# A change to a kernel

A Trainium2 kernel in raw Bass. Each change is traced through the code before it is run; then its result is given, and at the end why.

## The inputs

From the reference program:

~~~python
kernel_name = 'mk_flamingo_gated_d1_seqx_r8_8a0301'
~~~

The reference program's inputs, by name, type and shape:

~~~text
x: float32 [128, 64, 128]
ctx_1024: float32 [128, 64, 128]
g_xattn: float32 [1]
g_ffn: float32 [1]
L0_xattn_W_q: float32 [128, 128]
L0_xattn_b_q: float32 [128]
L0_xattn_W_k: float32 [128, 128]
L0_xattn_b_k: float32 [128]
L0_xattn_W_v: float32 [128, 128]
L0_xattn_b_v: float32 [128]
L0_xattn_W_o: float32 [128, 128]
L0_xattn_b_o: float32 [128]
L0_ffn_w_red: float32 [128, 16]
L0_ffn_wg: float32 [8, 16]
L0_ffn_W1: float32 [8, 128, 256]
L0_ffn_b1: float32 [8, 256]
L0_ffn_W2: float32 [8, 256, 128]
L0_ffn_b2: float32 [8, 128]
~~~

## The kernel

This version passes the check below. Parts that the changes do not touch are left out, as marked.

~~~python
from contextlib import ExitStack
import concourse.bass as bass
from concourse import mybir
ALU = mybir.AluOpType
ACT = mybir.ActivationFunctionType
F32 = mybir.dt.float32
BF16 = mybir.dt.bfloat16
U32 = mybir.dt.uint32
I32 = mybir.dt.int32
AX_X = mybir.AxisListType.X
P = 128
D = 128
H = 16
# ... lines 14 to 16 left out
N = B * S
CU = 4
CT = CU * P
NC = N // CT
NU = N // P
RT = 4
HI = H // RT
EPS = 1e-5
ISC = float(DK) ** -0.5
NE = 8
# ... lines 27 to 36 left out
LAG1, LAG2, LAGV, LAGO = 4, 10, 11, 12
# ... lines 38 to 42 left out
SLOTS = NU + LAGO
# ... lines 44 to 50 left out
def gated_block(nc, x, ctx_in, g_xattn, g_ffn, W_q, b_q, W_k, b_k, W_v, b_v, W_o, b_o, w_red, wg, W1, b1, W2, b2, out):
    es = ExitStack()
    with es:
        def sb(name, shape, dt=F32):
            return es.enter_context(nc.sbuf_tensor(name, shape, dt))
        def pb(name, shape, dt=F32):
            return es.enter_context(nc.psum_tensor(name, shape, dt))
        def sem(name):
            return es.enter_context(nc.semaphore(name))
# ... lines 60 to 64 left out
        ident = sb("ident", [P, P])
# ... lines 66 to 98 left out
        XR = sb("XR", [P, NU, RW])
        X = XR[:, :, 0:D]
# ... lines 101 to 109 left out
        cT, xwT = sb("cT", [P, CT]), sb("xwT", [P, P])
# ... lines 111 to 114 left out
        Kd = [sb(f"Kd{i}", [P, HI, CT], BF16) for i in range(2)]
        Qd = [sb(f"Qd{i}", [P, 2, CT]) for i in range(3)]
        V = [sb(f"V{i}", [P, CU, H, 32]) for i in range(3)]
        mx = [sb(f"mx{i}", [P, RT, P // RT]) for i in range(2)]
        mS = [sb(f"mS{i}", [P, P], BF16) for i in range(2)]
        MD = [sb(f"MD{i}", [P, 2, P], BF16) for i in range(2)]
        PT = [sb(f"PT{i}", [P, H, S]) for i in range(2)]
        TV = sb("TV", [P, 2 * CU, 32])
        rec = sb("rec", [P, 2 * CU, 2])
        NV = sb("NV", [P, 2 * CU, 2, DK])
        OT = [sb(f"OT{i}", [P, P]) for i in range(2)]
        rank, ebase = sb("rank", [P, NE]), sb("ebase", [P, NE])
        base = [sb(f"base{i}", [P, NE]) for i in range(len(GROUPS))]
        oh = sb("oh", [P, NU, NE], BF16)
        pos = sb("pos", [P, NU], U32)
        gn = max(b - a for a, b in GROUPS)
        ex, ey, ky = (sb(n, [P, gn, NE]) for n in ("ex", "ey", "ky"))
        col = sb("col", [P, 6, gn])
        blank = sb("blank", [P, RW])
        eid, row = sb("eid", [P, NT], I32), sb("row", [P, NT], I32)
        tile_i, tile_no = sb("tile_i", [P, T1], I32), sb("tile_no", [P, T1])
        cmpt = sb("cmpt", [P, T1, NE])
        rowf, rsum = sb("rowf", [P, T1]), sb("rsum", [P, T1])
        tl = sb("tl", [P, 10, NE])
        ti = sb("ti", [P, 2, NE], I32)
        edge = sb("edge", [P, NE + 1])
        bpos = sb("bpos", [P, NE], I32)
        rr = [sb(f"rr{i}", [P, RW]) for i in range(NB)]
        fo = [sb(f"fo{i}", [P, D]) for i in range(NB)]
        fx = [sb(f"fx{i}", [P, D]) for i in range(2)]
        fxT = [sb(f"fxT{i}", [P, P]) for i in range(2)]
        w1s = [sb(f"w1s{i}", [P, HID]) for i in range(2)]
# ... lines 147 to 153 stand in the diff
        we_in, bp_out, bs_in, w1_in, w1_ok = (sem(n) for n in ("we_in", "bp_out", "bs_in", "w1_in", "w1_ok"))
        ident_ok, const_ok, zero_v, zero_p = sem("ident_ok"), sem("const_ok"), sem("zero_v"), sem("zero_p")
        pstep, one_ok = sem("pstep"), sem("one_ok")
        hsel_ok, vden_ok, perm_ok, brow_ok, bvb_ok, sel_ok = (sem(n) for n in ("hsel_ok", "vden_ok", "perm_ok", "brow_ok", "bvb_ok", "sel_ok"))
        bcol_ps, b16_ok, tg_ok, bvo_ps, tgbo_ok = (sem(n) for n in ("bcol_ps", "b16_ok", "tg_ok", "bvo_ps", "tgbo_ok"))
        nrm_ok, wgn_ok, wgn_ps, wsum_ok, wgT_ok, wc_ps, wc_ok = (
            sem(n) for n in ("nrm_ok", "wgn_ok", "wgn_ps", "wsum_ok", "wgT_ok", "wc_ps", "wc_ok"))
        bhl_ok = sem("bhl_ok")
        chain = sem("chain")
        st_ok, mv_ok, ve_ok, rstd_ok, xn_ok, xb_ok = (
            sem(n) for n in ("st_ok", "mv_ok", "ve_ok", "rstd_ok", "xn_ok", "xb_ok"))
        xT_ps, cT_ps, xT_sb, cT_sb = (sem(n) for n in ("xT_ps", "cT_ps", "xT_sb", "cT_sb"))
        q_ps, k_ps, v_ps = (sem(n) for n in ("q_ps", "k_ps", "v_ps"))
        qb_ok, qf_ok, kb_ok, kT_ok, v_ok = (sem(n) for n in ("qb_ok", "qf_ok", "kb_ok", "kT_ok", "v_ok"))
        kd_in = [sem(f"kd_in{i}") for i in range(2)]
# ... lines 169 to 175 stand in the diff
            sem(n) for n in ("gsq_ok", "gve_ok", "g_pay", "xw_ps", "xwT_ok", "xwt_ps", "lgx_ok"))
        wt_ps, wt_ok, woc_ps, wox_ok, std_ok, peak_ok, lead_ok = (
            sem(n) for n in ("wt_ps", "wt_ok", "woc_ps", "wox_ok", "std_ok", "peak_ok", "lead_ok"))
        diff_ok, ex_ok, oh_ok, cnt_ps, cnt_rd, pos_ok, gate_ok = (
            sem(n) for n in ("diff_ok", "ex_ok", "oh_ok", "cnt_ps", "cnt_rd", "pos_ok", "gate_ok"))
        rec_out, rec_late, fill_out, blank_out = (sem(n) for n in ("rec_out", "rec_late", "fill_out", "blank_out"))
        eid_ok, row_ok, bpos_ok = sem("eid_ok"), sem("row_ok"), sem("bpos_ok")
        r_in = [sem(f"r_in{i}") for i in range(NB)]
        scat = [sem(f"scat{i}") for i in range(NB)]
        f_xn, f_tr, f_xT, f_h, f_w, f_gT, f_o, f_out = (
            sem(n) for n in ("f_xn", "f_tr", "f_xT", "f_h", "f_w", "f_gT", "f_o", "f_out"))
        NQK, NWI, NWE = 4, 9, 1 + NE
        def pv_turn(k):
            return k - LAGV + 1
        def block_of(t, b):
            return slice(32 * t, 32 * t + 32), slice(S * b, S * b + S)
        def tokens(n, b):
            u = n % CU
            return slice(P * u + S * b, P * u + S * b + S)
        peak_at, lead_at, pick_at, count_at, place_at, gate_at = (
            {route_slots(g)[i]: g for g in range(LAST)} for i in range(6))
        gate_done_at = {k + (g < LAST - 1): g for k, g in gate_at.items()}
        sends = {8: (0, 4), 9: (3, 1), 10: (3, 1), 11: (3, 1), 12: (3, 1), 13: (3, 1), 14: (3, 1), 15: (8, 0), 16: (4, 4),
                 17: (4, 4), 18: (1, 7)}
        last_count = m0[:, 2 * P:2 * P + (GROUPS[LAST][1] - GROUPS[LAST][0] + 1) * NE]
        def first_of_four(i):
            return (i if i < T1 else i - T1) % 4 == 0
        def four(i):
            return range(i, min(i + 4, T1 if i < T1 else NT))
        block = es.enter_context(nc.Block())
        @block.sync
        def _(sp):
# ... lines 208 to 246 left out
            def next_loads(s):
                if s + 2 < NC:
                    sp.wait_ge(cT_ps, s + 1)
                    load_c(s + 2)
                if s + 3 < NC:
# ... lines 252 to 254 left out
            for s in range(NC):
# ... lines 256 to 260 left out
                else:
                    sp.wait_ge(s1_ps, CU * (s - 1))
                for i in range(HI):
                    sp.dma_start(Kd[s % 2][i::HI, i, :], kb[i::HI, :]).then_inc(kd_in[s % 2], 16)
# ... lines 265 to 267 left out
                else:
                    sp.wait_ge(s2_ps, CU * (s - 2))
                for i in range(HI):
                    sp.dma_start(Qd[s % 3][i::HI, i // 2, :], Qf[i::HI, :]).then_inc(qd_in[s % 3], 16)
# ... lines 272 to 296 left out
            sp.wait_ge(rec_late, 16 * (NU - EARLY))
# ... lines 298 to 303 left out
        def _(pool):
            nc.gpsimd.memset(one[:, :], 1.0).then_inc(one_ok, 1)
            nc.gpsimd.memset(mhalf[:, :], -0.5)
            nc.gpsimd.memset(ident[:, :], 0.0).then_inc(pstep, 1)
            pool.wait_ge(pstep, 1)
            nc.gpsimd.affine_select(out=ident[:, :], in_=ident[:, :], compare_op=ALU.not_equal, fill=1.0, base=0,
                                    pattern=[[-1, P]], channel_multiplier=1).then_inc(ident_ok, 1)
            def deviation(c):
# ... lines 312 to 318 left out
                if c >= 3:
                    pool.wait_ge(lgx_ok, c - 2)
# ... lines 321 to 366 left out
            def constants():
# ... lines 368 to 377 left out
                nc.gpsimd.iota(pos[:, :].bitcast(I32), pattern=[[P, NU]], base=0, channel_multiplier=1).then_inc(pstep, 1)
# ... lines 379 to 387 left out
            def spread(c):
                pool.wait_ge(mS_ok, c + 1)
                if c == 0:
                    pool.wait_ge(imask_ok, 1)
                if c >= 2:
                    pool.wait_ge(s2_ps, CU * (c - 1))
                nc.gpsimd.tensor_tensor(MD[c % 2][:, :, :],
                                        mS[c % 2][:, :].rearrange("p (o t) -> p o t", o=1).to_broadcast([P, 2, P]),
                                        imask[:, :].rearrange("p (i o) -> p i o", o=1).to_broadcast([P, 2, P]),
                                        ALU.mult).then_inc(md_ok, 1)
            sent = 0
            for s in range(NC + 4):
                if 2 <= s < NC + 2:
# ... lines 401 to 404 left out
                if 2 <= s + 1 < NC:
# ... lines 406 to 423 left out
        def _(act):
# ... lines 425 to 429 left out
            nc.scalar.activation(warm[:, :], one[:, :], ACT.Copy)
            act.wait_ge(qk_in, 16 * NQK)
            def permuted(w, wp):
                nc.scalar.activation(wp[:, :].rearrange("p (t d i) -> p t d i", t=RT, d=DK),
                                     w[:, :].rearrange("p (t i d) -> p t d i", t=RT, d=DK), ACT.Copy).then_inc(perm_ok, 1)
            def permuted_biases():
                for i in range(2):
                    b_ = nc.scalar.activation(browp[:, i, :].rearrange("o (t d i) -> o t d i", t=RT, d=DK),
                                              brow[:, i, :].rearrange("o (t i d) -> o t d i", t=RT, d=DK), ACT.Copy)
                b_.then_inc(brow_ok, 1)
            permuted(wk, wkp)
            def bias_columns():
                act.wait_ge(bcol_ps, 1)
                nc.scalar.mul(b16[:, 0:1], m2[:, 0:1], ISC)
                nc.scalar.activation(b16[:, 1:2], m2[:, 1:2], ACT.Copy).then_inc(b16_ok, 1)
                act.wait_ge(b16_ok, 1)
                act.wait_ge(par_ok, 1)
                nc.scalar.activation(bkp[:, :], par[:, :], ACT.Copy, scale=b16[:, 1:2]).then_inc(bkp_ok, 1)
                act.wait_ge(bkp_ok, 1)
            def gate_exp(g):
                m = GROUPS[g][1] - GROUPS[g][0]
                act.wait_ge(diff_ok, g + 1)
                nc.scalar.activation(ey[:, 0:m, :], ex[:, 0:m, :], ACT.Exp).then_inc(ex_ok, 1)
            def gate_tanh(g):
                m = GROUPS[g][1] - GROUPS[g][0]
                act.wait_ge(diff_ok, g + 1)
                nc.scalar.activation(ey[:, 0:m, :], ex[:, 0:m, :], ACT.Tanh, scale=0.5).then_inc(ex_ok, 1)
            def squares(n):
# ... lines 458 to 463 left out
                nc.scalar.activation(dev2[:, :], X[:, n, :], ACT.Square, bias=XR[:, n, R_MEAN:R_MEAN + 1], scale=-1.0,
                                     accum_out=gsq[c % 2][:, u:u + 1]).then_inc(gsq_ok, 1)
            def reduced_weights():
                act.wait_ge(wgn_ps, 1)
                nc.scalar.activation(wredT[:, :], m2[0:GD, 0:P], ACT.Copy, accum_out=wmean[:, 0:1]).then_inc(wsum_ok, 1)
                act.wait_ge(wsum_ok, 1)
                nc.scalar.mul(wmean[:, 1:2], wmean[:, 0:1], -1.0 / D).then_inc(wsum_ok, 1)
                nc.scalar.activation(wgT[:, :], m2[0:GD, P:P + NE], ACT.Copy).then_inc(wgT_ok, 1)
                act.wait_ge(wsum_ok, 2)
                nc.scalar.activation(wredT[:, :], m2[0:GD, 0:P], ACT.Identity, bias=wmean[:, 1:2]).then_inc(wgT_ok, 1)
            def gate_weights_end():
                act.wait_ge(wc_ps, 1)
                nc.scalar.activation(wc[:, 0:NE], m2[:, 0:NE], ACT.Copy).then_inc(wc_ok, 1)
            def turned_weights():
                act.wait_ge(wt_ps, 1)
                nc.scalar.activation(wt[:, :, :].rearrange("p a c -> p (a c)"), pv[:, P:3 * P], ACT.Copy).then_inc(wt_ok, 1)
            def output_logits():
                act.wait_ge(woc_ps, 1)
                nc.scalar.activation(clog[:, :], pv[:, NX:2 * NX], ACT.Copy)
                nc.scalar.activation(wox[:, D:DX], pv[:, 0:NX], ACT.Copy).then_inc(wox_ok, 1)
            def turned_context(s):
                act.wait_ge(cT_ps, s + 1)
                if s >= 1:
                    act.wait_ge(v_ps, s)
                nc.scalar.activation(cT[:, :], m1[:, :], ACT.Copy).then_inc(cT_sb, 1)
            def keys(s):
                act.wait_ge(k_ps, s + 1)
                if s >= 1:
                    act.wait_ge(kd_in[(s - 1) % 2], 16 * HI * ((s - 1) // 2 + 1))
                nc.scalar.activation(kb[:, :], m1[:, :], ACT.Identity, bias=b16[:, 1:2]).then_inc(kb_ok, 1)
            def keys_turned(s):
                if s >= 3:
                    act.wait_ge(s2_ps, CU * (s - 2))
                for p in range(2):
                    i = nc.scalar.activation(kT[s % 3][:, :, :, p, :], m1[:, :].rearrange("r (u b k) -> r u b k", u=CU, b=2),
                                             ACT.Identity, bias=bkp[:, p:p + 1], scale=par[:, p:p + 1])
                i.then_inc(kT_ok, 1)
            def f_turned(k):
                act.wait_ge(f_tr, k + 1)
                if k >= 2:
                    act.wait_ge(f_h, k - 1)
                nc.scalar.activation(fxT[k % 2][:, :], sc[:, k % 2, 0:P], ACT.Copy).then_inc(f_xT, 1)
            def f_gelu(i):
                act.wait_ge(f_h, i + 1)
                if i >= 2:
                    act.wait_ge(f_o, i - 1)
                nc.scalar.activation(fgT[i % 2][:, :, :].rearrange("p m t -> p (m t)"), sc[:, 2 + i % 2, 0:HID],
                                     ACT.Gelu).then_inc(f_gT, 1)
            for k in range(SLOTS):
                s, j = k // CU, k % CU
# ... lines 514 to 528 stand in the diff
                    permuted_biases()
                    bias_columns()
                    keys(0)
                if j == 0 and s < NC:
                    act.wait_ge(xT_ps, s + 1)
                    if s >= 2:
                        act.wait_ge(xw_ps, s - 1)
                    nc.scalar.activation(xT[s % 2][:, :], m0[:, :], ACT.Copy).then_inc(xT_sb, 1)
                if k == 0:
                    keys_turned(0)
                    act.wait_ge(w_in, 16 * NWI)
                    nc.scalar.activation(tg[:, :], gx[:, :], ACT.Tanh)
                    nc.scalar.activation(tgf[:, :], gf[:, :], ACT.Tanh).then_inc(tg_ok, 1)
                if j == 0 and 1 <= s < NC:
                    turned_context(s)
                if j == 1 and 1 <= s < NC:
                    keys(s)
                    keys_turned(s)
                if j == 2 and s < NC:
                    act.wait_ge(q_ps, s + 1)
                    if s >= 2:
                        act.wait_ge(s1_ps, CU * (s - 1))
                    nc.scalar.activation(qb[s % 2][:, :], m0[:, :], ACT.Identity, bias=b16[:, 0:1], scale=ISC).then_inc(qb_ok, 1)
                    if s >= 1:
                        act.wait_ge(qd_in[(s - 1) % 3], 16 * HI * ((s - 1) // 3 + 1))
                    nc.scalar.activation(Qf[:, :], m0[:, :], ACT.Identity, bias=b16[:, 0:1], scale=ISC).then_inc(qf_ok, 1)
                if j == 3 and s < NC:
                    act.wait_ge(v_ps, s + 1)
                    if s < 3:
                        act.wait_ge(zero_p, s + 1)
                    else:
                        act.wait_ge(pv_ps, pv_turn(CU * (s - 3) + CU - 1 + LAGV))
                    for p in range(2):
                        r = slice(S * p, S * p + S)
# ... lines 563 to 578 stand in the diff
                    turned_weights()
                if k == 10:
                    output_logits()
                if k - LAGO - 1 >= 0:
                    squares(k - LAGO - 1)
                if k in gate_at:
                    gate_exp(gate_at[k])
                if k == SLOTS - 3:
                    nc.scalar.activation(warm[:, :], one[:, :], ACT.Gelu)
                if k >= SLOTS - 2:
                    f_turned(k - SLOTS + 2)
                if k == SLOTS - 1:
                    f_gelu(0)
            for k in range(2, NT + 1):
                if k < NT:
                    f_turned(k)
                if k == 2:
                    squares(NU - 1)
                f_gelu(k - 1)
                if k == 7:
                    gate_tanh(LAST)
        @block.vector
        def _(dve):
            vc = [0]
            def link(i):
                vc[0] += 1
                i.then_inc(chain, 1)
                dve.wait_ge(chain, vc[0])
            link(nc.vector.memset(hsel[:, :], 0.0))
# ... lines 608 to 611 left out
            nc.vector.tensor_reduce(par[:, :], ident[:, :].rearrange("p (a l) -> p l a", l=2), AX_X, ALU.add).then_inc(par_ok, 1)
            nc.vector.memset(mx[0][:, :, :], 0.0)
            nc.vector.memset(mx[1][:, :, :], 0.0)
# ... lines 615 to 660 left out
            nc.vector.tensor_reduce(nrm[:, 0:1], wg2[:, :], AX_X, ALU.add).then_inc(nrm_ok, 1)
            nc.vector.memset(Qd[1][:, :, :], 0.0).then_inc(zero_v, 1)
            norm(1)
            def bias_row():
                dve.wait_ge(bvo_ps, 1)
                link(nc.vector.tensor_tensor(tgbo[:, :], m2[:, 128:128 + D], bo[:, :], ALU.add))
                dve.wait_ge(tg_ok, 1)
                link(nc.vector.tensor_scalar(tgbo[:, :], tgbo[:, :], tg[:, 0:1], None, ALU.mult))
                link(nc.vector.tensor_reduce(bmean[:, 0:1], tgbo[:, :], AX_X, ALU.add))
                nc.vector.tensor_scalar_mul(bmean[:, 1:2], bmean[:, 0:1], 1.0 / D).then_inc(tgbo_ok, 1)
            def make_masks():
                with nc.allow_low_precision("zeros and ones"):
                    nc.vector.tensor_reduce(imask[:, :], ident[:, :].rearrange("p (a i l) -> p i a l", i=2, l=2),
                                            mybir.AxisListType.XY, ALU.add).then_inc(imask_ok, 1)
                link(nc.vector.tensor_reduce(usum[:, :].rearrange("p (a o) -> p a o", o=1),
                                             ident[:, :].rearrange("p (t a i) -> p a t i", t=RT, i=HI),
                                             mybir.AxisListType.XY, ALU.add))
                dve.wait_ge(par_ok, 1)
                link(nc.vector.tensor_tensor(upar[:, :, :], usum[:, 0:CU].rearrange("p (u o) -> p u o", o=1).to_broadcast([P, CU, 2]),
                                             par[:, :].rearrange("p (o l) -> p o l", o=1).to_broadcast([P, CU, 2]), ALU.mult))
                nc.vector.tensor_copy(usel[:, :, :, :].rearrange("p u l k -> p (u l) k"),
                                      upar[:, :, :].rearrange("p u (l o) -> p (u l) o", o=1).to_broadcast([P, 2 * CU, S])
                                      ).then_inc(sel_ok, 1)
            def v_sums(i):
                dve.wait_ge(hsel_ok, 1)
                dve.wait_ge(zero_p, i + 1)
                nc.vector.tensor_copy(V[i][:, :, :, 2 * DK:2 * DK + 2].rearrange("p u h r -> p (u h) r"),
                                      hsel[:, :].rearrange("p (o l) -> p o l", o=1).to_broadcast([P, CU * H, 2])
                                      ).then_inc(vden_ok, 1)
            def gate_weights():
                dve.wait_ge(nrm_ok, 2)
                link(nc.vector.tensor_scalar_max(nrm[:, 2:3], nrm[:, 1:2], 1e-4))
                link(nc.vector.reciprocal(nrm[:, 0:1], nrm[:, 2:3]))
# ... lines 694 to 703 stand in the diff
                dve.wait_ge(we_in, 16)
                link(nc.vector.tensor_copy(bhl[:, 0, :], bw[:, :]))
                link(nc.vector.tensor_tensor(br[:, 0, :], bw[:, :], bhl[:, 0, :], ALU.subtract))
                link(nc.vector.tensor_copy(bhl[:, 1, :], br[:, 0, :]))
                link(nc.vector.tensor_tensor(br[:, 1, :], br[:, 0, :], bhl[:, 1, :], ALU.subtract))
                nc.vector.tensor_copy(bhl[:, 2, :], br[:, 1, :]).then_inc(bhl_ok, 1)
            def wide(ap, m):
                return ap.rearrange("p (u o) -> p u o", o=1).to_broadcast([P, m, NE])
            def per_expert(ap, m):
                return ap.rearrange("p (o e) -> p o e", o=1).to_broadcast([P, m, NE])
            def route_peak(g):
                f, l = GROUPS[g]
                m = l - f
                e_, c_ = ex[:, 0:m, :], col[:, :, 0:m]
                dve.wait_ge(x1_ok, l)
                link(nc.vector.tensor_tensor(e_, XR[:, f:l, D:D + NE], per_expert(clog[:, 0:NE], m), ALU.add))
                nc.vector.tensor_reduce(c_[:, 0], e_, AX_X, ALU.max).then_inc(peak_ok, 1)
            def route_lead(g):
                m = GROUPS[g][1] - GROUPS[g][0]
                e_, k_, c_ = ex[:, 0:m, :], ky[:, 0:m, :], col[:, :, 0:m]
                dve.wait_ge(peak_ok, g + 1)
                link(nc.vector.tensor_tensor(e_, e_, wide(c_[:, 0], m), ALU.subtract))
                nc.vector.scalar_tensor_tensor(out=k_, in0=e_, scalar=0.0, in1=per_expert(rank[:, :], m), op0=ALU.is_equal,
                                               op1=ALU.mult).then_inc(lead_ok, 1)
            def route_pick(g):
                f, l = GROUPS[g]
                m = l - f
                k_, c_ = ky[:, 0:m, :], col[:, :, 0:m]
                dve.wait_ge(lead_ok, g + 1)
                link(nc.vector.tensor_reduce(c_[:, 1], k_, AX_X, ALU.max))
# ... lines 734 to 741 left out
            def route_place(g):
# ... lines 743 to 747 left out
                with nc.allow_low_precision("whole numbers"):
                    nc.vector.tensor_reduce(pos[:, f:l], k_, AX_X, ALU.add).then_inc(pos_ok, 1)
                dve.wait_ge(g_pay, l // CU)
                nc.vector.tensor_tensor(e_, e_, XR[:, f:l, R_RSTD:R_RSTD + 1].to_broadcast([P, m, NE]), ALU.mult).then_inc(diff_ok, 1)
            def route_gate(g):
# ... lines 753 to 761 left out
                link(nc.vector.tensor_reduce(c_[:, 3], ey[:, 0:m, :], AX_X, ALU.add))
# ... lines 763 to 774 left out
            def tile_experts(first, count, ends):
# ... lines 776 to 779 left out
                link(nc.vector.tensor_reduce(rsum[:, 0:count], cm, AX_X, ALU.add))
                nc.vector.tensor_scalar_min(eid[:, first:first + count], rsum[:, 0:count], float(NE - 1)).then_inc(eid_ok, 1)
            def tile_rows(first, count, jumps, shift):
# ... lines 783 to 787 left out
                link(nc.vector.tensor_reduce(rsum[:, 0:count], cm, AX_X, ALU.add))
# ... lines 789 to 827 left out
                    tile_experts(T1, T2, tl[:, 8, :])
                if part == 6:
                    tile_rows(T1, T2, tl[:, 9, :], tl[:, 4, 0:1])
            def f_norm(i):
                q, p = i % NB, i % 2
                dve.wait_ge(r_in[q], 16 * (i // NB) + 16)
                if i >= 2:
                    dve.wait_ge(f_tr, i - 1)
                nc.vector.tensor_scalar(fx[p][:, 0:D - 1], rr[q][:, 0:D - 1], rr[q][:, R_MEAN:R_MEAN + 1], rr[q][:, R_RSTD:R_RSTD + 1],
                                        ALU.subtract, ALU.mult).then_inc(f_xn, 1)
            e_of = {}
            def f_weights(i):
                if first_of_four(i):
                    dve.wait_ge(eid_ok, 1 if i < T1 else 2)
                    e_of.update(zip(four(i), nc.values_load_multi_w_load_instructions(
                        eid[0:1, four(i).start:four(i).stop], (mybir.EngineType.DVE,), min_val=0, max_val=NE - 1,
                        skip_runtime_bounds_check_because="a count of experts, cut at the last one")[1]))
                if i == 0:
                    dve.wait_ge(bs_in, 32)
                if i >= 2:
                    dve.wait_ge(f_h, i - 1)
                nc.vector.tensor_copy(w1s[i % 2][:, :], w1[:, bass.ds(e_of.pop(i), 1), :].rearrange("p o h -> p (o h)")
                                      ).then_inc(f_w, 1)
            for k in range(SLOTS):
                s, j = k // CU, k % CU
                n = k - LAG1
                if 0 <= n < NU:
                    c, u = n // CU, n % CU
# ... lines 856 to 869 stand in the diff
                    dve.wait_ge(xb_ok, n // CU + 1)
                    dve.wait_ge(lgx_ok, n // CU + 1)
                    nc.vector.scalar_tensor_tensor(out=XR[:, n, 0:DX], in0=pv[:, 2 * P:2 * P + DX], scalar=tg[:, 0:1], in1=XR[:, n, 0:DX],
                                                   op0=ALU.mult, op1=ALU.add).then_inc(x1_ok, 1)
                n = k - LAGV
                if 0 <= n < NU:
                    dve.wait_ge(tv_ok, n + 1)
                    nc.vector.reciprocal(rec[:, :, :], TV[:, :, 2 * DK:2 * DK + 2]).then_inc(rec_ok, 1)
                if 2 * CU <= k + 6 < NU:
                    stat_sum(k + 6)
                if 0 <= n < NU:
                    dve.wait_ge(rec_ok, n + 1)
                    nc.vector.tensor_tensor(NV[:, :, :, :], TV[:, :, 0:2 * DK].rearrange("p a (l d) -> p a l d", l=2),
                                            rec[:, :, :].rearrange("p a (l o) -> p a l o", o=1).to_broadcast([P, 2 * CU, 2, DK]),
                                            ALU.mult).then_inc(nv_ok, 1)
                if 2 * CU <= k + 7 < NU:
                    stat(k + 7)
# ... lines 887 to 894 stand in the diff
                if k == 2:
                    bias_row()
                if 5 <= k < 7:
                    i = nc.vector.memset(Qd[2][:, k - 5, :], 0.0)
                    if k == 6:
                        i.then_inc(zero_v, 1)
                if k == 10:
                    split_biases()
                if k in (3, 4, 7):
                    v_sums((3, 4, 7).index(k))
                if k in gate_done_at:
                    route_gate(gate_done_at[k])
                if k in peak_at:
                    route_peak(peak_at[k])
                if k in lead_at:
                    route_lead(lead_at[k])
                if k in pick_at:
                    route_pick(pick_at[k])
                if k in count_at:
                    route_count(count_at[k], m0)
                if k in place_at:
                    route_place(place_at[k])
                listed = route_slots(LISTED)[3]
                for part, at in enumerate((listed, listed + 1, listed + 5, listed + 6, listed + 7)):
                    if k == at:
                        whole_tiles(part)
                if k in (SLOTS - 4, SLOTS - 3):
                    f_weights(k - SLOTS + 4)
                if k >= SLOTS - 3:
                    f_norm(k - SLOTS + 3)
            def f_end(i):
# ... lines 926 to 929 left out
                nc.vector.scalar_tensor_tensor(out=fo[q][:, :], in0=(m0, m1)[i % 2][:, 0:D], scalar=rr[q][:, R_GATE:R_GATE + 1],
# ... lines 931 to 951 left out
        def _(pe):
            def setup_attention():
                pe.wait_ge(brow_ok, 1)
                pe.wait_ge(pstep, 1)
                for g in range(2):
                    i = nc.tensor.matmul(m2[:, g:g + 1], browp[0:1, g, :], one[0:1, 0:1], start=True, stop=True)
                i.then_inc(bcol_ps, 1)
            def setup_out():
                pe.wait_ge(bvb_ok, 1)
                pe.wait_ge(b16_ok, 1)
                nc.tensor.matmul(m2[:, 128:128 + D], bvb[:, :], wox[:, 0:D], start=True, stop=True).then_inc(bvo_ps, 1)
            def setup_gate():
                pe.wait_ge(w_in, 16 * NWI)
                pe.wait_ge(tgbo_ok, 1)
                nc.tensor.transpose(m2[0:GD, 0:P], wred[:, :], ident[:, :])
                pe.wait_ge(wgn_ok, 1)
                nc.tensor.transpose(m2[0:GD, P:P + NE], wgn[:, :], ident[0:NE, 0:NE]).then_inc(wgn_ps, 1)
            def setup_turn():
                nc.tensor.transpose(pv[:, P:2 * P], wox[:, 0:D], ident[:, :])
                nc.tensor.transpose(pv[:, 2 * P:3 * P], tgbo[:, :], ident[:, :]).then_inc(wt_ps, 1)
            def setup_logits():
                pe.wait_ge(wt_ok, 1)
                pe.wait_ge(wc_ok, 1)
                for a in range(2):
                    i = nc.tensor.matmul(pv[:, NX * a:NX * a + NX], wt[:, a, :], wc[:, 0:NX], start=True, stop=True,
                                         skip_group_check=True)
                i.then_inc(woc_ps, 1)
            def setup_gate_end():
                pe.wait_ge(wgT_ok, 2)
                nc.tensor.matmul(m2[:, 0:NE], wredT[:, :], wgT[:, :], start=True, stop=True).then_inc(wc_ps, 1)
            def scores2(n):
                c, u = n // CU, n % CU
                for t in range(RT):
                    r = slice(32 * t, 32 * t + 32)
                    nc.tensor.matmul(sc[:, t, 256:512].rearrange("p (b i q) -> p i b q", b=2, i=2),
                                     usel[r, u, :, :].rearrange("r l k -> r (l k)"),
                                     MD[c % 2][r, :, :].rearrange("r i (b q) -> r i b q", b=2),
                                     start=True, stop=False, skip_group_check=True)
                for b in range(2):
                    for t in range(RT):
                        r = slice(32 * t, 32 * t + 32)
                        m = nc.tensor.matmul(sc[:, t, 256 + P * b:256 + P * b + P].rearrange("p (i q) -> p i q", i=2),
# ... lines 994 to 1009 stand in the diff
                    if n % CU == 0:
                        pe.wait_ge(qb_ok, c + 1)
# ... lines 1012 to 1020 stand in the diff
                        pe.wait_ge(md_ok, c + 1)
                        pe.wait_ge(kT_ok, c + 1)
                        pe.wait_ge(qd_in[c % 3], 16 * HI * (c // 3 + 1))
                    if n == 0:
                        pe.wait_ge(sel_ok, 1)
# ... lines 1026 to 1032 stand in the diff
                m = l - f
                pe.wait_ge(oh_ok, g + 1)
                nc.tensor.matmul(o[:, 0:m * NE], tri[:, :], oh[:, f:l, :].rearrange("p u e -> p (u e)"), start=True, stop=False,
                                 skip_group_check=True)
                for u in range(m):
                    i = nc.tensor.matmul(o[:, (u + 1) * NE:(m + 1) * NE].rearrange("p (w e) -> p w e", e=NE), ones[:, :],
                                         oh[:, f + u:f + u + 1, :].to_broadcast([P, m - u, NE]), start=False, stop=(u == m - 1),
                                         skip_group_check=True)
                i.then_inc(cnt_ps, 1)
            def values(k):
                n, no = k - LAGV, k - LAGO
                if k == LAGV:
                    pe.wait_ge(vden_ok, 3)
                    pe.wait_ge(wox_ok, 1)
                if no >= 1:
                    pe.wait_ge(x1_ok, min(no, NU))
                last = None
                if 0 <= n < NU:
                    c, u = n // CU, n % CU
                    pe.wait_ge(pt_ok, n + 1)
                    if u == 0:
                        pe.wait_ge(v_ok, c + 1)
                    if n >= 1:
                        pe.wait_ge(tv_ok, n)
                    vf = V[c % 3][:, :, :, :].rearrange("p u h r -> p (u h r)")
                    for i in range(2):
                        for b in range(2):
                            for t in range(RT):
                                at = 32 * (H * u + 8 * b + 2 * t + i)
                                last = nc.tensor.matmul(
                                    pv[32 * t:32 * t + 32, P * b:P * b + P].rearrange("p (h i q) -> p i h q", h=2, i=2)[:, i],
                                    vf[:, at:at + 32], PT[n % 2][:, HI * t + 2 * b + i, :].rearrange("p (h q) -> p h q", h=2),
                                    start=True, stop=True, skip_group_check=True)
                if 0 <= no < NU:
                    pe.wait_ge(ot_ok, no + 1)
                    last = nc.tensor.matmul(pv[:, 2 * P:2 * P + DX], OT[no % 2][:, :], wox[:, :], start=True, stop=True,
                                            skip_group_check=True)
                if last is not None:
                    last.then_inc(pv_ps, 1)
            def x_logits(c):
                pe.wait_ge(xT_sb, c + 1)
# ... lines 1074 to 1079 stand in the diff
                i.then_inc(xw_ps, 1)
            def context(s):
                pe.wait_ge(c_in[s % 2], 16 * (s // 2 + 1))
                if s >= 1:
                    pe.wait_ge(v_ok, s)
                for u in range(CU):
                    i = nc.tensor.transpose(m1[:, P * u:P * u + P], C[s % 2][:, u, :], ident[:, :])
                i.then_inc(cT_ps, 1)
            def keys(s):
                pe.wait_ge(cT_sb, s + 1)
                if s == 0:
                    pe.wait_ge(perm_ok, 1)
                nc.tensor.matmul(m1[:, :], wkp[:, :], cT[:, :], start=True, stop=True).then_inc(k_ps, 1)
            def f_rows(k):
                pe.wait_ge(f_xn, k + 1)
                nc.tensor.transpose(sc[:, k % 2, 0:P], fx[k % 2][:, :], ident[:, :]).then_inc(f_tr, 1)
            def f_hidden(k):
                p = k % 2
                pe.wait_ge(f_xT, k + 1)
                pe.wait_ge(f_w, k + 1)
                for m in range(HH):
                    i = nc.tensor.matmul(sc[:, 2 + p, P * m:P * m + P],
                                         w1s[p][:, P * m:P * m + P],
                                         fxT[p][:, :], start=True, stop=True, skip_group_check=True)
                i.then_inc(f_h, 1)
# ... lines 1105 to 1110 stand in the diff
                    f_hidden(0)
                    f_rows(1)
                values(k)
                if k == SLOTS - 2:
# ... lines 1115 to 1120 stand in the diff
                        keys(0)
                        setup_attention()
                    pe.wait_ge(xn_ok, s + 1)
                    if s >= 1:
                        pe.wait_ge(qf_ok, s)
                    for u in range(CU):
                        i = nc.tensor.transpose(m0[:, P * u:P * u + P], xn[:, u, :], ident[:, :])
# ... lines 1128 to 1139 stand in the diff
                    pe.wait_ge(xT_sb, s + 1)
                    if s == 0:
                        pe.wait_ge(perm_ok, 2)
                    if k - 1 in count_at:
                        pe.wait_ge(cnt_rd, count_at[k - 1] + 1)
                    nc.tensor.matmul(m0[:, :], wqp[:, :], xT[s % 2][:, :], start=True, stop=True).then_inc(q_ps, 1)
                if j == 3 and s < NC:
                    pe.wait_ge(kb_ok, s + 1)
                    pe.wait_ge(kT_ok, s + 1)
                    for u in range(CU):
                        for b in range(2):
                            for p in range(2):
                                i = nc.tensor.matmul(m1[S * p:S * p + S, D * u + S * b:D * u + S * b + S],
                                                     cT[:, P * u + S * b:P * u + S * b + S], wv[:, p, :], start=True, stop=True,
                                                     skip_group_check=True)
                    i.then_inc(v_ps, 1)
                if k == 2:
                    setup_out()
                if k == 4:
                    setup_gate()
                if k == 5:
                    setup_turn()
                if k == 6:
                    setup_gate_end()
                if k == 8:
                    setup_logits()
                if k in count_at:
                    pe.wait_ge(xT_sb, min(s + 1, NC))
                    pe.wait_ge(qf_ok, min(s, NC))
                    count(count_at[k], m0)
# ... lines 1170 to 1176 left out
            def f_back(k):
# ... lines 1178 to 1182 left out
                o = (m0, m1)[p][:, 0:D]
# ... lines 1184 to 1224 left out
~~~

## The check

Each version is built for the chip and then run in the instruction-level simulator with its race detector on. The run must end, and the outputs must be finite and agree with the reference within bounds. A version can fail by a data race, a semaphore race, a deadlock, NaN or inf, wrong values, a read of memory that it has not written, or a refusal by the build. The simulator fills memory that was never written with NaN and refuses most reads of bytes that still belong to an earlier tile.

## Change 1, to the kernel above

~~~diff
--- before.py
+++ after.py
@@ -147,7 +147,9 @@
         fgT = [sb(f"fgT{i}", [P, HH, P]) for i in range(2)]
         sc = pb("sc", [P, RT, 512])
         pv = pb("pv", [P, 512])
-        m0, m1, m2 = (pb(n, [P, 512]) for n in ("m0", "m1", "m2"))
+        m0, m1 = (pb(n, [P, 512]) for n in ("m0", "m1"))
+        hi = pb("hi", [P, 2, 256])
+        m2, m2x = sc[:, 2, 0:256], sc[:, 3, 0:P]
         x_in = [sem(f"x_in{i}") for i in range(3)]
         c_in = [sem(f"c_in{i}") for i in range(2)]
         qk_in, w_in = sem("qk_in"), sem("w_in")
@@ -169,7 +171,8 @@
         qd_in = [sem(f"qd_in{i}") for i in range(3)]
         md_ok = sem("md_ok")
         imask_ok, par_ok, bkp_ok = sem("imask_ok"), sem("par_ok"), sem("bkp_ok")
-        s1_ps, mxa_ok, mx_ok, mT_ps, mS_ok, s2_ps, pt_ok = (sem(n) for n in ("s1_ps", "mxa_ok", "mx_ok", "mT_ps", "mS_ok", "s2_ps", "pt_ok"))
+        s1_ps, mxa_ok, mx_ok, mT_ps, mS_ok, s2_ps, pth_ok, pt_ok, s1h_ps = (
+            sem(n) for n in ("s1_ps", "mxa_ok", "mx_ok", "mT_ps", "mS_ok", "s2_ps", "pth_ok", "pt_ok", "s1h_ps"))
         pv_ps, tv_ok, rec_ok, nv_ok, ot_ok, x1_ok = (
             sem(n) for n in ("pv_ps", "tv_ok", "rec_ok", "nv_ok", "ot_ok", "x1_ok"))
         gsq_ok, gve_ok, g_pay, xw_ps, xwT_ok, xwt_ps, lgx_ok = (
@@ -514,15 +517,24 @@
                 n = k - LAG2
                 if 0 <= n < NU:
                     act.wait_ge(s2_ps, n + 1)
-                    act.wait_ge(mxa_ok, min(k - LAG1 + 1, NU))
                     if n >= 2:
                         act.wait_ge(pv_ps, pv_turn(n - 2 + LAGV))
                     pt = PT[n % 2][:, :, :].rearrange("p (t i) q -> p t (i q)", t=RT)
-                    nc.scalar.activation(pt[:, 0:2], sc[:, 0:2, 256:512], ACT.Exp)
-                    act.wait_ge(mx_ok, min(k - LAG1 + 1, NU))
-                    nc.scalar.activation(pt[:, 2:4], sc[:, 2:4, 256:512], ACT.Exp).then_inc(pt_ok, 1)
+                    nc.scalar.activation(pt[:, 2:4], sc[:, 2:4, 256:512], ACT.Exp).then_inc(pth_ok, 1)
+                    act.wait_ge(mxa_ok, min(k - LAG1 + 1, NU))
+                    nc.scalar.activation(pt[:, 0:2], sc[:, 0:2, 256:512], ACT.Exp).then_inc(pt_ok, 1)
                 if k == 7:
                     gate_weights_end()
+                if j == 0 and 2 <= s < NC + 2:
+                    act.wait_ge(mT_ps, s - 1)
+                    if s >= 4:
+                        act.wait_ge(md_ok, s - 3)
+                    nc.scalar.activation(mS[s % 2][:, :], m2[:, 0:P], ACT.Copy, scale=-1.0).then_inc(mS_ok, 1)
+                if j == 3 and 1 <= s < NC + 1:
+                    act.wait_ge(xw_ps, s)
+                    if s >= 2:
+                        act.wait_ge(xwt_ps, s - 1)
+                    nc.scalar.activation(xwT[:, :], m2[:, P:2 * P], ACT.Copy).then_inc(xwT_ok, 1)
                 if k == 0:
                     turned_context(0)
                     permuted(wq, wqp)
@@ -563,16 +575,6 @@
                         i = nc.scalar.activation(V[s % 3][r, :, :, DK * p:DK * p + DK].rearrange("p u h d -> p (u h) d"),
                                                  m1[r, :].rearrange("p (a d) -> p a d", d=DK), ACT.Copy)
                     i.then_inc(v_ok, 1)
-                if j == 0 and 2 <= s < NC + 2:
-                    act.wait_ge(mT_ps, s - 1)
-                    if s >= 4:
-                        act.wait_ge(md_ok, s - 3)
-                    nc.scalar.activation(mS[s % 2][:, :], m2[:, 0:P], ACT.Copy, scale=-1.0).then_inc(mS_ok, 1)
-                if j == 3 and 1 <= s < NC + 1:
-                    act.wait_ge(xw_ps, s)
-                    if s >= 2:
-                        act.wait_ge(xwt_ps, s - 1)
-                    nc.scalar.activation(xwT[:, :], m2[:, P:2 * P], ACT.Copy).then_inc(xwT_ok, 1)
                 if k == 5:
                     reduced_weights()
                 if k == 6:
@@ -694,10 +696,11 @@
                 nc.vector.tensor_scalar(wgn[:, :], wgs[:, :], nrm[:, 0:1], None, ALU.mult).then_inc(wgn_ok, 1)
             def x_logits(c):
                 dve.wait_ge(xwt_ps, c + 1)
-                dve.wait_ge(mS_ok, c + 1)
+                if CU * (c + 2) >= LAG2:
+                    dve.wait_ge(pth_ok, CU * (c + 2) - LAG2 + 1)
                 dve.wait_ge(std_ok, c + 1)
                 nc.vector.tensor_tensor(XR[:, CU * c:CU * c + CU, D:D + NE],
-                                        m2[:, 2 * P:3 * P].rearrange("p (u r) -> p u r", u=CU)[:, :, 0:NE],
+                                        m2x.rearrange("p (u r) -> p u r", u=CU)[:, :, 0:NE],
                                         std[c % 3][:, :].rearrange("p (u o) -> p u o", o=1).to_broadcast([P, CU, NE]),
                                         ALU.mult).then_inc(lgx_ok, 1)
             def split_biases():
@@ -856,14 +859,15 @@
                     dve.wait_ge(s1_ps, n + 1)
                     if c >= 2 and u == 0:
                         dve.wait_ge(mT_ps, c - 1)
-                    for t, done in ((0, mxa_ok), (2, mx_ok)):
+                    for t, src, done in ((0, sc[:, 0:2, 0:256], mxa_ok), (2, hi[:, :, :], mx_ok)):
                         nc.vector.tensor_reduce(mx[c % 2][:, t:t + 2, HI * u:HI * u + HI],
-                                                sc[:, t:t + 2, 0:256].rearrange("p t (i k) -> p t i k", i=HI),
-                                                AX_X, ALU.max).then_inc(done, 1)
+                                                src.rearrange("p t (i k) -> p t i k", i=HI), AX_X, ALU.max).then_inc(done, 1)
                 n = k - LAGV
                 if 0 <= n < NU:
                     dve.wait_ge(pv_ps, pv_turn(k))
                     nc.vector.transpose(TV[:, :, :].rearrange("p a r -> p (a r)"), pv[:, 0:2 * P]).then_inc(tv_ok, 1)
+                if j == 0 and 2 <= s < NC + 2:
+                    x_logits(s - 2)
                 n = k - LAGO
                 if 0 <= n < NU:
                     dve.wait_ge(pv_ps, pv_turn(k))
@@ -887,8 +891,6 @@
                 if 0 <= n < NU:
                     dve.wait_ge(nv_ok, n + 1)
                     nc.vector.transpose(OT[n % 2][:, :], NV[:, :, :, :].rearrange("p a l d -> p (a l d)")).then_inc(ot_ok, 1)
-                if j == 1 and 2 <= s < NC + 2:
-                    x_logits(s - 2)
                 if k == 1:
                     gate_weights()
                     make_masks()
@@ -994,16 +996,17 @@
                                              kT[c % 3][r, u, b, :, :].rearrange("r l k -> r (l k)"),
                                              Qd[c % 3][r, :, tokens(n, b)], start=False, stop=True, skip_group_check=True)
                 m.then_inc(s2_ps, 1)
-            def scores1(n):
+            def scores1(n, tiles):
                 c = n // CU
-                for t in range(RT):
+                for t in tiles:
                     for b in range(2):
                         r, o = block_of(t, b)
-                        m = nc.tensor.matmul(sc[o, t, 0:256].rearrange("p (i k) -> p i k", i=HI),
+                        to = sc[o, t, 0:256] if t < 2 else hi[o, t - 2, :]
+                        m = nc.tensor.matmul(to.rearrange("p (i k) -> p i k", i=HI),
                                              qb[c % 2][r, tokens(n, b)], Kd[c % 2][r, :, tokens(n, b)],
                                              start=True, stop=True, skip_group_check=True)
-                m.then_inc(s1_ps, 1)
-            def peaks(k):
+                return m
+            def peaks_first(k):
                 n = k - LAG1
                 if 0 <= n < NU:
                     c = n // CU
@@ -1012,9 +1015,17 @@
                         pe.wait_ge(kd_in[c % 2], 16 * HI * (c // 2 + 1))
                     if n:
                         pe.wait_ge(mx_ok, n)
-                    scores1(n)
+                    scores1(n, (2,)).then_inc(s1h_ps, 1)
+            def peaks(k):
+                n = k - LAG1
+                if 0 <= n < NU:
+                    if n and k < LAG2:
+                        pe.wait_ge(mxa_ok, n)
+                    scores1(n, (0, 1))
+                    pe.wait_ge(s1h_ps, n + 1)
+                    scores1(n, (3,)).then_inc(s1_ps, 1)
             def scores(k):
-                n = k - LAG2
+                n, s, j = k - LAG2, k // CU, k % CU
                 if 0 <= n < NU:
                     c = n // CU
                     if n % CU == 0:
@@ -1026,7 +1037,12 @@
                         pe.wait_ge(wc_ok, 1)
                     else:
                         pe.wait_ge(pt_ok, n)
-                    pe.wait_ge(mx_ok, min(k - LAG1, NU))
+                    if j == 1 or n == 0:
+                        pe.wait_ge(mS_ok, s - 1)
+                        pe.wait_ge(lgx_ok, s - 1)
+                    if j == 0:
+                        pe.wait_ge(xwT_ok, min(s - 1, NC))
+                    pe.wait_ge(mxa_ok, min(k - LAG1, NU))
                     scores2(n)
             def count(g, o):
                 f, l = GROUPS[g]
@@ -1074,6 +1090,8 @@
                 pe.wait_ge(wc_ok, 1)
                 if c >= 1:
                     pe.wait_ge(lgx_ok, c)
+                if CU * c + 2 * CU - 1 >= LAG2:
+                    pe.wait_ge(pth_ok, CU * c + 2 * CU - LAG2)
                 for u in range(CU):
                     i = nc.tensor.matmul(m2[32 * u:32 * u + 32, P:2 * P], wc[:, :], xT[c % 2][:, P * u:P * u + P],
                                          start=True, stop=True, skip_group_check=True)
@@ -1105,6 +1123,7 @@
             pe.wait_ge(ident_ok, 1)
             for k in range(SLOTS):
                 s, j = k // CU, k % CU
+                peaks_first(k)
                 scores(k)
                 peaks(k)
                 if k == SLOTS - 1:
@@ -1115,6 +1134,14 @@
                     f_rows(0)
                 if j == 3 and 1 <= s < NC + 1:
                     x_logits(s - 1)
+                if j == 0 and 2 <= s < NC + 2:
+                    pe.wait_ge(xwT_ok, s - 1)
+                    if k >= LAG2:
+                        pe.wait_ge(pth_ok, k - LAG2 + 1)
+                    nc.tensor.transpose(m2x, xwT[:, :], ident[:, :]).then_inc(xwt_ps, 1)
+                    pe.wait_ge(mx_ok, CU * (s - 1))
+                    nc.tensor.transpose(m2[:, 0:P], mx[s % 2][:, :, :].rearrange("p t r -> p (t r)"),
+                                        ident[:, :]).then_inc(mT_ps, 1)
                 if j == 0 and s < NC:
                     if s == 0:
                         context(0)
@@ -1128,12 +1155,6 @@
                     i.then_inc(xT_ps, 1)
                     if s >= 1:
                         context(s)
-                if j == 0 and 2 <= s < NC + 2:
-                    pe.wait_ge(xwT_ok, s - 1)
-                    nc.tensor.transpose(m2[:, 2 * P:3 * P], xwT[:, :], ident[:, :]).then_inc(xwt_ps, 1)
-                    pe.wait_ge(mx_ok, CU * (s - 1))
-                    nc.tensor.transpose(m2[:, 0:P], mx[s % 2][:, :, :].rearrange("p t r -> p (t r)"),
-                                        ident[:, :]).then_inc(mT_ps, 1)
                 if j == 1 and 1 <= s < NC:
                     keys(s)
                 if j == 2 and s < NC:
~~~

### Trace

1. Hunks in diff order.
- Allocation: bank `m2` goes. `hi` [P,2,256] comes in, and `m2` = `sc[:, 2, 0:256]`, `m2x` = `sc[:, 3, 0:P]`.
- Semaphores: `pth_ok` and `s1h_ps` are added.
- ACT: the Exp of tiles 2,3 comes first (`pth_ok`), then the Exp of tiles 0,1 after `mxa_ok`. The `mS` and `xwT` copies move up in the slot.
- DVE `x_logits`: reads `m2x`, waits `pth_ok` in place of `mS_ok`, and moves from j==1 to j==0.
- DVE maxima: tiles 2,3 are read from `hi`.
- PE `scores1`: takes tiles. `peaks_first` does tile 2; `peaks` does 0,1, then 3.
- PE `scores`: new waits on `mS_ok`, `lgx_ok`, `xwT_ok`; `mx_ok` becomes `mxa_ok`.
- PE `x_logits`: new `pth_ok` wait.
- PE slot loop: `peaks_first` is called first, and the two j==0 transposes move ahead of the xn transposes.

2. PSUM space. `sc` is 4 x 512 fp32 = 4 banks, `pv` 1, `m0` and `m1` 2, `hi` 2 x 256 x 4 = 2048 bytes = 1. The total is 8 banks of 8. The widest printed use of `m2` is `m2[:, 128:128 + D]` and `m2[:, P:2 * P]`, both ending at 256, so the views cover them. This closes.

3. Do tiles 2 and 3 collide in `hi`? They use row tiles 64-95 and 96-127 and write the same bank and partitions. The Trainium skill's PSUM page says that two TensorE writes from different row tiles of one tiling mode into one bank x quadrant raise a collision. `scores1(n, (2,)).then_inc(s1h_ps, 1)` and `pe.wait_ge(s1h_ps, n + 1)` before `scores1(n, (3,))` separate them by completion. Tiles 0 and 1 stay in banks 0 and 1. Reuse of `hi` for n waits `mx_ok` >= n, which follows the DVE read of n-1. This closes.

4. Banks 0 and 1: PE against DVE and ACT. Before `scores2(n)` stand `pt_ok` >= n (both Exps of n-1) and `mxa_ok` >= k-4 (the maxima of the previous slot). For k < 10, `peaks` itself waits `mxa_ok` >= n. ACT reads banks 0,1 only after `mxa_ok` >= k-3, which needs `s1_ps`, posted after the tile 0,1 writes. ACT no longer needs `mx_ok`, since it never reads `hi`. Separated.

5. Bank 2 at j==3, PE `x_logits(c)`. The slot is k = 4c+7 and its scores are n = 4c-3. The wait is `pth_ok` >= 4c+8-10 = 4c-2 = n+1. For c=1: k=11, n=1, wait 2, which is right. For c=0: k=7, no Exp has run and the guard 7 >= 10 is false; `wc_ok` covers the ACT read of `m2[:, 0:NE]`. For the last, c=NC-1: k=NU+3, n=NU-7, reachable. ACT then reads `m2[:, P:2 * P]`, and PE's next write to bank 2 is at j==0, behind `xwT_ok` >= min(s-1, NC). With k=12, s=3 that is 2, and the `xwT` copy of slot 11 (s=2) is the second. This closes.

6. Banks 2 and 3 at j==0. PE waits `xwT_ok` >= s-1 and, from k=12, `pth_ok` >= k-9, then writes `m2x` and `m2[:, 0:P]`. ACT's `pth_ok` increment needs only `s2_ps`, posted earlier in the same slot, so no cycle forms. DVE `x_logits` with c = s-2 waits `xwt_ps` >= c+1 and `pth_ok` >= 4(c+2)-9 = k-9. At k=12 that is 3, i.e. Exp n=2 is done, so bank 3 has no ACT reader left. Does any start=True fall inside the open group of `scores2`? Its start=True and start=False matmuls are contiguous in PE order, so none does.

7. Early bank 2 setup. bcol at k=0 precedes bvo at k=2 through `b16_ok`. `setup_gate` at k=4 waits `tgbo_ok`, after the DVE read in `bias_row`. `setup_gate_end` waits `wgT_ok` 2, after the ACT reads. `scores2(0)` at k=10 waits `wc_ok`. All are ordered.

8. The new release of banks 2,3 before `scores2`:
`if j == 1 or n == 0: pe.wait_ge(mS_ok, s - 1); pe.wait_ge(lgx_ok, s - 1)`.
First trip: k=10, s=2, n=0 waits for 1 and 1. ACT's `mS` copy at k=8 is the first increment, and DVE's `x_logits(0)` at k=8 is the first of `lgx_ok`. Both are reachable.
Next: k=13, s=3 waits for 2 and 2, produced at k=12. Also reachable.
Middle: k=4s+1 with s=NC+1, i.e. k=NU+5, n=NU-5, waits for NC. ACT's copy at s=NC+1 is the last one allowed by `2 <= s < NC + 2`, and it is increment number NC. Reachable.

9. Is there a later trip with j==1? `scores` runs while n = k-10 < NU, so its last slot is k = NU+9. CU = 4 and NU = 4*NC, so s = (4*NC+9)//4 = NC+2 and j = 1. SLOTS = NU+12, so the slot exists, and n = NU-1 passes `0 <= n < NU`. PE executes `pe.wait_ge(mS_ok, NC + 1)`.
The increments of `mS_ok` come from the ACT line guarded by `j == 0 and 2 <= s < NC + 2`: s = 2 to NC+1, a total of NC. At s = NC+2 there is no copy. `lgx_ok` has the same guard on DVE and also totals NC. The neighbouring wait is clamped, `min(s - 1, NC)`; these two are not.
Pool's `spread(c)` waits `mS_ok` >= c+1 and is sent under `2 <= s < NC + 2`, which fits a total of NC. Some lines are left out, but every printed producer stops at NC.

10. What follows from PE stopping there? `scores2(NU-1)` never issues, so `s2_ps` stays at NU-1. ACT at slot NU+9 waits `s2_ps` >= NU for ever, and DVE runs out of `pv_ps` increments at slot NU+10. Nothing outside PE can raise `mS_ok`. The stall holds on every schedule.

11. Remaining places. `f_rows` and `f_hidden` reuse `sc` only from SLOTS-2 = NU+10, after the stuck slot. In DVE's slot order, `x_logits` at j==0 waits for a PE transpose that follows `values(k)`. `values(k)` needs `tv_ok` >= n and `x1_ok` >= no, both from earlier DVE slots, so no earlier cycle exists.

12. Weighing. The bank sharing holds in the first and middle trips: steps 3 to 7 found no unordered access. The fault is an off-by-the-tail wait: at k = NU+9 PE waits for NC+1 increments of a semaphore that gets NC. It is certain, and nothing found earlier precedes it. The forecast is a hang near the end of the attention slots.

Verdict before the run: it deadlocks (chance of passing: 3 in 100).

### Result

The version deadlocked.

~~~text
DeadlockException: Deadlock detected!
simulate(): machine quiescent with 6 timeline(s) still parked — deadlock:
  Core 0: PE is stuck at I-10091 (EventSemaphore, just before kernel.py:988): mS_ok (Sem169) is 16 and must be >= 17. Everything found on this core that adds to it has run; ACT I-2850 (Activation, kernel.py:532) is the last in program order.
  Core 0: SP is stuck at I-482 (TensorLoad, kernel.py:284): scat0 (Sem224) is 0 and must be >= 16. PL I-1621 (DMACopy, kernel.py:423) would add 16, but comes 12 instructions after I-1602, where PL is stuck; 4 more instructions would add to it.
  Core 0: DVE is stuck at I-5007 (StreamTranspose, kernel.py:868): pv_ps (Sem174) is 62 and must be >= 63. PE I-10124 (Matmult, kernel.py:1084) would add 1, but comes 30 instructions after I-10091, where PE is stuck; 2 more instructions would add to it.
  Core 0: PL is stuck at I-1602 (RegisterMove, just before kernel.py:358): gate_ok (Sem200) is 6 and must be >= 7. DVE I-5023 (TensorScalarPtr, kernel.py:767) would add 1, but comes 8 instructions after I-5007, where DVE is stuck; 1 more instruction would add to it.
  Core 0: ACT is stuck at I-2890 (EventSemaphore, just before kernel.py:523): s2_ps (Sem170) is 63 and must be >= 64. PE I-10103 (Matmult, kernel.py:995) would add 1, but comes 12 instructions after I-10091, where PE is stuck.
~~~

## Trying a fix

Step 9 found this fault. With `NC` = 16 and `NU` = 64, PE's `mS_ok` is 16 and must be >= 17, the unclamped `s - 1` in slot `NU` + 9 = 73. ACT's `s2_ps` at 63 of 64 and DVE's `pv_ps` at 62 of 63 follow from it.

~~~diff
--- before.py
+++ after.py
@@ -1039,6 +1039,6 @@
                         pe.wait_ge(pt_ok, n)
                     if j == 1 or n == 0:
-                        pe.wait_ge(mS_ok, s - 1)
-                        pe.wait_ge(lgx_ok, s - 1)
+                        pe.wait_ge(mS_ok, min(s - 1, NC))
+                        pe.wait_ge(lgx_ok, min(s - 1, NC))
                     if j == 0:
                         pe.wait_ge(xwT_ok, min(s - 1, NC))
~~~

Slot 73 now asks both semaphores for 16, which the last ACT copy and the last DVE `x_logits` supply in slot 68. Earlier trips keep their counts, and no transpose into banks 2 or 3 comes between slots 68 and 73, so no release is lost. The other printed tail counts stay within `NU` or `NC`. What remains is a race or a tail fault in the feed-forward reuse of `sc` that the hang hid; `values` waits for `pt_ok` first, so this looks small. Chance of passing: 90 in 100.

The patched version passed the check.

The run confirms that both clamped waits are reachable and that no fault lay behind the hang in the simulator; the patched version was not run on a chip. This cures the fault. It gives up no overlap and no part of the change: slot 69 already asked both semaphores for 16, so in slot 73 the clamped waits add nothing. No run tested either clamp alone, and no other printed place needs mending. Not every other printed tail count stays within `NU` or `NC`: DVE's wait for `pv_turn(k)` in slot 75 asks `pv_ps` for 65, which is `NU` + 1. PE posts one increment in each of slots 11 to 75, so 65 is reachable.

## Why change 1 failed

The rule comes from the code: a wait must not exceed the total that its producers can reach. Before the change `scores` had no wait on `mS_ok` or `lgx_ok`, and needed none: `m2` was a bank of its own, so `scores2` never wrote where the ACT copy or the DVE logit read was reading.

The `lgx_ok` clamp is needed by the same arithmetic, though no run reached that wait unclamped.

A chip would hang as well: the Trainium skill's page on debugging hangs lists unsatisfiable semaphore waits as a cause.

The trace in hindsight. Step 9 decided it, by carrying `scores` to its last slot.

Step 10, "DVE runs out of `pv_ps` increments at slot NU+10": the true slot is NU+9. `pv_turn(73)` is 63, and slots 11 to 72 give 62.

Step 10, "Nothing outside PE can raise `mS_ok`": PE does not raise it; ACT does, and its 16 increments are spent.

Step 6, "needs only `s2_ps`": for n >= 2 it also waits for `pv_ps` >= n-1, posted by PE one slot earlier, so there is still no cycle.

The omitted lines that step 9 flagged are settled by the message: no further adder to `mS_ok` was found. The patched version keeps the bank sharing of steps 3 to 7 and passes, which settles those doubts for the simulator.

To carry over. When a wait whose target grows with the slot is added to a software-pipelined loop, evaluate it at the consumer's last drain slot and compare it with the producer guard's total, even where a neighbouring wait is already clamped.
